# Start-up of the attention block: operand-selection PSUM banks, warm-up matmuls, and the waits of the first block's score maxima

A Trainium2 kernel in raw Bass, reviewed for correctness before it was run.

## The reference

~~~python
import numpy as np
import jax
import jax.numpy as jnp
def _softmax(x, axis=-1):
    return jax.nn.softmax(x, axis=axis)
def _gelu(x):
    return jax.nn.gelu(x, approximate=True)
def _silu(x):
    return jax.nn.silu(x)
def _sigmoid(x):
    return jax.nn.sigmoid(x)
def _layernorm(x, axis=-1, eps=1e-05):
    m = jnp.mean(x, axis=axis, keepdims=True)
    v = jnp.var(x, axis=axis, keepdims=True)
    return (x - m) / jnp.sqrt(v + eps)
def _scatter_add(tgt, idx, src, axis=0):
    return tgt.at[idx].add(src)
def _segment_sum(src, seg, n):
    return jax.ops.segment_sum(src, seg, n)
kernel_name = 'mk_conv_attn_hybrid_d2_conv_nchw128_r2_6cfd5d'
def setup_inputs(seed: int=0):
    np.random.seed(seed)
    _w = jnp.asarray
    def _rec_inputs():
        import jax
        import jax.numpy as jnp
        _gk = jax.random.key(seed)
        x = -0.000929 + 1 * jax.random.normal(jax.random.fold_in(_gk, 1), (2, 64, 32, 32), jnp.float32)
        return x
    x = _rec_inputs()
    def _L0_conv_setup():
        import jax, jax.numpy as jnp
        import numpy as np
        B, C, H, W = (2, 64, 32, 32)
        NUM_HEADS = 8
        GN_GROUPS = 8
        GN_EPS = 1e-05
        key = jax.random.key(seed)
        ks = jax.random.split(key, 11)
        s = 0.02
        return {'x': jax.random.normal(ks[0], (B, C, H, W), dtype=jnp.float32), 'Wq': jax.random.normal(ks[1], (C, C), dtype=jnp.float32) * s, 'bq': jnp.zeros((C,), dtype=jnp.float32), 'Wk': jax.random.normal(ks[2], (C, C), dtype=jnp.float32) * s, 'bk': jnp.zeros((C,), dtype=jnp.float32), 'Wv': jax.random.normal(ks[3], (C, C), dtype=jnp.float32) * s, 'bv': jnp.zeros((C,), dtype=jnp.float32), 'Wo': jax.random.normal(ks[4], (C, C), dtype=jnp.float32) * s, 'bo': jnp.zeros((C,), dtype=jnp.float32), 'gn_w': jnp.ones((C,), dtype=jnp.float32), 'gn_b': jnp.zeros((C,), dtype=jnp.float32)}
    _L0_conv_all = _L0_conv_setup()
    _L0_conv_in = {k: v for k, v in _L0_conv_all.items() if k in ('Wq', 'bq', 'Wk', 'bk', 'Wv', 'bv', 'Wo', 'bo', 'gn_w', 'gn_b')}
    del _L0_conv_all
    def _L1_attn_setup():
        import jax, jax.numpy as jnp
        import numpy as np
        B, N, D = (8, 1024, 64)
        N_LAYER, N_HEAD = (4, 8)
        PARAMS_STD = 0.05
        def _attention(V, Q, Z):
            n = Z.shape[1]
            Attn = jnp.einsum('bni,ij,bmj->bnm', Z, Q, Z)
            values = jnp.einsum('ij,bnj->bni', V, Z)
            return jnp.einsum('bnm,bmi->bni', Attn, values) / n
        key = jax.random.key(seed)
        kz, kv, kq = jax.random.split(key, 3)
        Z = jax.random.normal(kz, (B, N, D), dtype=jnp.float32)
        v_matrix = PARAMS_STD * jax.random.normal(kv, (N_LAYER, N_HEAD, 1, D, D), dtype=jnp.float32)
        q_matrix = PARAMS_STD * jax.random.normal(kq, (N_LAYER, N_HEAD, 1, D, D), dtype=jnp.float32)
        return {'Z': Z, 'v_matrix': v_matrix, 'q_matrix': q_matrix}
    _L1_attn_all = _L1_attn_setup()
    _L1_attn_in = {k: v for k, v in _L1_attn_all.items() if k in ('v_matrix', 'q_matrix')}
    del _L1_attn_all
    def _L1_ffn_setup():
        import jax, jax.numpy as jnp
        import numpy as np
        B, N, D, C, E, K = (8, 4096, 64, 64, 8, 2)
        key = jax.random.key(seed)
        k0, k1, k2 = jax.random.split(key, 3)
        x = jax.random.normal(k0, (B, N, D), dtype=jnp.float32)
        router_w = jax.random.normal(k1, (D, E), dtype=jnp.float32) * 0.05
        router_b = jnp.zeros((E,), dtype=jnp.float32)
        expert_w = jax.random.normal(k2, (E, D, C), dtype=jnp.float32) * (1.0 / np.sqrt(D))
        expert_b = jnp.zeros((E, C), dtype=jnp.float32)
        return {'x': x, 'router_w': router_w, 'router_b': router_b, 'expert_w': expert_w, 'expert_b': expert_b}
    _L1_ffn_all = _L1_ffn_setup()
    _L1_ffn_in = {k: v for k, v in _L1_ffn_all.items() if k in ('router_w', 'router_b', 'expert_w', 'expert_b')}
    del _L1_ffn_all
    return {'x': x, 'L0_conv_Wq': _L0_conv_in['Wq'], 'L0_conv_bq': _L0_conv_in['bq'], 'L0_conv_Wk': _L0_conv_in['Wk'], 'L0_conv_bk': _L0_conv_in['bk'], 'L0_conv_Wv': _L0_conv_in['Wv'], 'L0_conv_bv': _L0_conv_in['bv'], 'L0_conv_Wo': _L0_conv_in['Wo'], 'L0_conv_bo': _L0_conv_in['bo'], 'L0_conv_gn_w': _L0_conv_in['gn_w'], 'L0_conv_gn_b': _L0_conv_in['gn_b'], 'L1_attn_v_matrix': _L1_attn_in['v_matrix'], 'L1_attn_q_matrix': _L1_attn_in['q_matrix'], 'L1_ffn_router_w': _L1_ffn_in['router_w'], 'L1_ffn_router_b': _L1_ffn_in['router_b'], 'L1_ffn_expert_w': _L1_ffn_in['expert_w'], 'L1_ffn_expert_b': _L1_ffn_in['expert_b']}
def reference(x, L0_conv_Wq, L0_conv_bq, L0_conv_Wk, L0_conv_bk, L0_conv_Wv, L0_conv_bv, L0_conv_Wo, L0_conv_bo, L0_conv_gn_w, L0_conv_gn_b, L1_attn_v_matrix, L1_attn_q_matrix, L1_ffn_router_w, L1_ffn_router_b, L1_ffn_expert_w, L1_ffn_expert_b):
    import jax
    import jax.numpy as jnp
    def _L0_conv_ref(x, Wq, bq, Wk, bk, Wv, bv, Wo, bo, gn_w, gn_b):
        import jax, jax.numpy as jnp
        import numpy as np
        B, C, H, W = (2, 64, 32, 32)
        NUM_HEADS = 8
        GN_GROUPS = 8
        GN_EPS = 1e-05
        b, c, h, w = x.shape
        nh = NUM_HEADS
        dh = c // nh
        scale = dh ** (-0.5)
        x_seq = x.reshape(b, c, h * w).transpose(0, 2, 1)
        def proj(W, bias):
            y = jnp.einsum('bnc,dc->bnd', x_seq, W) + bias
            return y.reshape(b, -1, nh, dh).transpose(0, 2, 1, 3)
        q = proj(Wq, bq)
        k = proj(Wk, bk)
        v = proj(Wv, bv)
        attn = jnp.einsum('bhnd,bhmd->bhnm', q, k) * scale
        attn = jax.nn.softmax(attn, axis=-1)
        out = jnp.einsum('bhnm,bhmd->bhnd', attn, v)
        out = out.transpose(0, 2, 1, 3).reshape(b, -1, c)
        out = jnp.einsum('bnc,dc->bnd', out, Wo) + bo
        out = out.transpose(0, 2, 1).reshape(b, c, h, w)
        g = GN_GROUPS
        og = out.reshape(b, g, c // g, h, w)
        mean = jnp.mean(og, axis=(2, 3, 4), keepdims=True)
        var = jnp.var(og, axis=(2, 3, 4), keepdims=True)
        og = (og - mean) * jax.lax.rsqrt(var + GN_EPS)
        normed = og.reshape(b, c, h, w) * gn_w[None, :, None, None] + gn_b[None, :, None, None]
        return normed + x
    def _L1_attn_ref(Z, v_matrix, q_matrix):
        import jax, jax.numpy as jnp
        import numpy as np
        B, N, D = (8, 1024, 64)
        N_LAYER, N_HEAD = (4, 8)
        PARAMS_STD = 0.05
        def _attention(V, Q, Z):
            n = Z.shape[1]
            Attn = jnp.einsum('bni,ij,bmj->bnm', Z, Q, Z)
            values = jnp.einsum('ij,bnj->bni', V, Z)
            return jnp.einsum('bnm,bmi->bni', Attn, values) / n
        n_layer, n_head = (v_matrix.shape[0], v_matrix.shape[1])
        for i in range(n_layer):
            Zi = Z
            residues = jnp.zeros_like(Zi)
            for j in range(n_head):
                Vij = v_matrix[i, j, 0]
                Qij = q_matrix[i, j, 0]
                residues = residues + _attention(Vij, Qij, Zi)
            Z = Zi + residues / n_head
        return Z
    def _L1_ffn_ref(x, router_w, router_b, expert_w, expert_b):
        import jax, jax.numpy as jnp
        import numpy as np
        B, N, D, C, E, K = (8, 4096, 64, 64, 8, 2)
        router_probs = jax.nn.softmax(x @ router_w + router_b, axis=-1)
        top_p, top_i = jax.lax.top_k(router_probs, K)
        top_p = top_p / jnp.sum(top_p, axis=-1, keepdims=True)
        expert_out = jnp.einsum('bnd,edc->bnec', x, expert_w) + expert_b
        gathered = jnp.take_along_axis(expert_out, top_i[..., None], axis=2)
        return jnp.einsum('bnk,bnkc->bnc', top_p, gathered)
    def _gn(v, G=32, eps=1e-05):
        B_, C_, H_, W_ = v.shape
        g = v.reshape(B_, G, C_ // G, H_, W_)
        m = jnp.mean(g, axis=(2, 3, 4), keepdims=True)
        s = jnp.var(g, axis=(2, 3, 4), keepdims=True)
        return ((g - m) / jnp.sqrt(s + eps)).reshape(v.shape)
    def _ln_c(v, eps=1e-06):
        m = jnp.mean(v, axis=1, keepdims=True)
        s = jnp.var(v, axis=1, keepdims=True)
        return (v - m) / jnp.sqrt(s + eps)
    def _ln_t(v, eps=1e-05):
        m = jnp.mean(v, axis=-1, keepdims=True)
        s = jnp.var(v, axis=-1, keepdims=True)
        return (v - m) / jnp.sqrt(s + eps)
    def _to_tokens(v):
        B_, C_, H_, W_ = v.shape
        return v.reshape(B_, C_, H_ * W_).transpose(0, 2, 1)
    def _from_tokens(t, like):
        B_, C_, H_, W_ = like.shape
        return t.transpose(0, 2, 1).reshape(B_, C_, H_, W_)
    x = _L0_conv_ref(x, L0_conv_Wq, L0_conv_bq, L0_conv_Wk, L0_conv_bk, L0_conv_Wv, L0_conv_bv, L0_conv_Wo, L0_conv_bo, L0_conv_gn_w, L0_conv_gn_b)
    t = _to_tokens(x)
    t = t + _L1_attn_ref(_ln_t(t), L1_attn_v_matrix, L1_attn_q_matrix)
    t = t + _L1_ffn_ref(_ln_t(t), L1_ffn_router_w, L1_ffn_router_b, L1_ffn_expert_w, L1_ffn_expert_b)
    x = _from_tokens(t, x)
    return x
_drawn_inputs = setup_inputs
def setup_inputs(seed=0):
    import zlib
    import numpy as np
    out = dict(_drawn_inputs(seed))
    spreads = {'L0_conv_bq': (0.0, 0.8),
     'L0_conv_bk': (0.0, 0.8),
     'L0_conv_bv': (0.0, 0.1),
     'L0_conv_bo': (0.0, 0.1),
     'L0_conv_gn_w': (1.0, 0.2),
     'L0_conv_gn_b': (0.0, 0.1),
     'L1_ffn_router_b': (0.0, 0.1),
     'L1_ffn_expert_b': (0.0, 0.317)}
    factors = {'L0_conv_Wq': 6.742, 'L0_conv_Wk': 8.0, 'L0_conv_Wv': 4.363}
    for name, (base, spread) in spreads.items():
        noise = np.random.default_rng([zlib.crc32(name.encode()), seed]).standard_normal(out[name].shape)
        drawn = base * np.exp(spread * noise) if base else spread * noise
        out[name] = jnp.asarray(drawn.astype(out[name].dtype))
    for name, factor in factors.items():
        out[name] = (out[name] * factor).astype(out[name].dtype)
    return out
~~~

## The kernel before

This version passed the check below.

Parts that the change does not touch are left out, as marked.

~~~python
from contextlib import ExitStack
import concourse.bass as bass
from concourse import mybir
ALU = mybir.AluOpType
ACT = mybir.ActivationFunctionType
AX_X = mybir.AxisListType.X
F32 = mybir.dt.float32
BF16 = mybir.dt.bfloat16
U32 = mybir.dt.uint32
P = 128
B = 2
C = 64
N = 1024
H = 8
DH = C // H
HG = 4
NG = H // HG
NH = 512
HALVES = N // NH
TT = N // P
QB = 256
QT = QB // P
BLOCKS = [(b, g, qb) for b in range(B) for g in range(NG) for qb in range(N // QB)]
UNITS = TT * len(BLOCKS)
PAIRS = HG // 2
VW = 32
LAYERS = 4
NHEAD = 8
E = 8
SCALE = float(DH) ** -0.5
EPS = 1e-5
PARTS = 3
STORED = PARTS + 2
PART_ROWS = DH * PARTS
ZERO_FROM = 64
MAX_ROW = 96
SCORE_ROWS = MAX_ROW + 3
WARM_COLS = 256
SELECTED = [("q", 0, 0), ("k", 0, 0), ("k", 0, 1), ("k", 1, 0), ("k", 1, 1),
            ("q", 1, 0), ("k", 2, 0), ("k", 2, 1), ("k", 3, 0), ("k", 3, 1)]
SELECT_BEFORE = [0, 0, 0, 1, 2, 3, 3, 4, 5, 6]
SELECTED_NEED = [3, 3, 5, 5, 8, 8, 10, 10]
SEL_BANKS = (4, 5)
LEAD = 15
PV_LAG = 3
ST_BANKS = (4, 5, 6)
PV_BANK = 7
P_RING = 8
IN_REST = 10
PROJ_BANKS = (1, 3)
CEN_BANKS = (0, 2)
YT_BANKS = (6, 7, 0, 1)
GT_BANKS = (2, 5)
GB_BANKS = (3, 4, 5, 0, 1)
MOE_BANKS = (6, 7)
GB_LAG = 4
MOE = [(c, b, k) for c in range(2) for k in range(E // 2) for b in range(B)]
BY_POOL = [i for i in range(len(MOE)) if i % 3 == 1]
BY_DVE = [i for i in range(len(MOE)) if i not in BY_POOL]
SCALED = 6
def conv_attn_hybrid_kernel(nc, x, wqk, sel, wv, wo, cols, bv_row, vt, q_pairs, router, expw, expb, rb_row, consts, cbf, ones, out):
    with ExitStack() as ctx:
        def sb(name, shape, dt=F32):
            return ctx.enter_context(nc.sbuf_tensor(name, shape, dt))
        def sem(name):
            return ctx.enter_context(nc.semaphore(name))
        parts_dram = nc.dram_tensor("parts_scratch", (B, STORED, P, N), BF16, kind="Internal").ap()
        max_dram = nc.dram_tensor("max_scratch", (len(BLOCKS), 3 * HG * QT, P), BF16, kind="Internal").ap()
        psum = ctx.enter_context(nc.psum_tensor("psum", [P, 8, 512], F32))
        cen2 = psum[:, 2:6, :].rearrange("p a (h n) -> p (a h) n", h=2)
        x_sb = sb("x_sb", [P, N])
        wqk_sb = sb("wqk_sb", [P, B, P])
        wv_sb = sb("wv_sb", [P, P])
        sel_sb = sb("sel_sb", [P, 2, HG, PARTS, MAX_ROW], BF16)
        idle = sb("idle", [P, WARM_COLS], BF16)
        wo_sb = sb("wo_sb", [P, P])
        cols_sb = sb("cols_sb", [P, 4])
        bv_sb = sb("bv_sb", [P, P])
        vt_sb = sb("vt_sb", [P, LAYERS, 2, NHEAD // 2 * C])
        q_pair = sb("q_pair", [P, LAYERS, NHEAD // 2, C])
        rw_sb = sb("rw_sb", [P, B * E])
        expw_sb = sb("expw_sb", [P, E // 2, C])
        expb_sb = sb("expb_sb", [P, P])
        rb_sb = sb("rb_sb", [P, E])
        consts_sb = sb("consts_sb", [P, 6, P])
        eye2_sb = sb("eye2_sb", [P, C])
        ident, centre, neg_avg, avg, diag_mask, ident_n = (consts_sb[:, i, :] for i in range(6))
        weight_sb = sb("weight_sb", [P, E])
        cbf_sb = sb("cbf_sb", [P, 1 + B * E // 2, P], BF16)
        ident_bf = cbf_sb[:, 0, :]
        select = cbf_sb[:, 1:, :]
        part = [sb(f"part{i}", [P, B, N], BF16) for i in range(3)]
        rest = sb("rest", [P, B, N])
        warm = sb("warm", [P, 2])
        qop = sb("qop", [P, B, H, N], BF16)
        kop = sb("kop", [P, B, H, N], BF16)
        v_aug = sb("v_aug", [P, TT, B, H, VW])
        negmax_half = sb("negmax_half", [P, 2, HALVES, HG * QT])
        negmax = sb("negmax", [P, 2, HG * QT])
        max_rest = sb("max_rest", [P, 2, HG * QT])
        max_part = sb("max_part", [P, 2, 3, HG * QT], BF16)
        max_row = sb("max_row", [3 * HG * QT, 2, P], BF16)
        probs = sb("probs", [P, P_RING, HG, QB])
        o_sb = sb("o_sb", [P, 2, QB])
        rden = sb("rden", [P, 2, QT, HG])
        attn = sb("attn", [P, TT, B, C])
        spare_q = qop[:].rearrange("p b h n -> p (b h n)").bitcast(F32)
        y = spare_q[:, 0:2 * N].rearrange("p (t b u c) -> p t b u c", t=TT, b=B, u=2)
        yt2 = spare_q[:, 2 * N:4 * N].rearrange("p (b n) -> p b n", b=B)
        res = spare_q[:, 4 * N:5 * N]
        scaled = spare_q[:, 5 * N:5 * N + SCALED * NH].rearrange("p (i n) -> p i n", n=NH)
        spare = probs[:].rearrange("p u j n -> p (u j n)").rearrange("p (a n) -> p a n", n=N)
        aff, t1, z_t, t2 = (spare[:, i, :] for i in range(4))
        gate_copy = spare[:, 4, :].rearrange("p (i n) -> p i n", n=NH)
        z, sq = (spare[:, i, :].rearrange("p (t c) -> p t c", c=P) for i in (6, 7))
        attn_t = sb("attn_t", [P, N])
        bn = sb("bn", [P, 2, 6])
        mv = sb("mv", [P, 2])
        neg_mean, mean_b, diff, dev, grstd, gain, shift = (sb(n, [P, 1]) for n in ("neg_mean", "mean_b", "diff", "dev", "grstd", "gain", "shift"))
# ... lines 120 to 149 left out
        names = (
            "warm in_x in_qk in_c in_v in_sel in_bv idle_ready sel_full sel_act sel_dve v_out parts1_in parts1 in_ident in_rest zeroed_q zeroed_q1 zeroed_k zeroed_v v_ready qk_full part_h part_r part_m part_l v_full "
            "slot_full slot_free st_full exp_done pv_done o_copied out_written pool_chain max_ready max_split max_out "
            "dve_chain proj_full crw_full crw_ready mean_ready mean_full dev_ready var_full "
# ... lines 154 to 157 left out
        S = {n: sem(n) for n in names}
        ops_ready = [[sem(f"ops_ready{b}{g}") for g in range(NG)] for b in range(B)]
        mrow_in = [sem(f"mrow_in{i}") for i in range(2)]
        N_OPS = [[PARTS, 2 * PARTS], [2 * PARTS, 2 * PARTS]]
        parts_out = [sem(f"parts_out{b}") for b in range(B)]
        jobs_at = {}
        EARLY = TT * (len(BLOCKS) - 2) + PV_LAG + 3
        for u in range(-LEAD, UNITS + 8):
            v = u + LEAD
            jobs = []
            if 0 <= v < UNITS:
                blk, k = divmod(v, TT)
                jobs += [("max", blk, k, c) for c in range(HALVES)]
            if v >= TT + 2 and (v - 2) % TT == 0 and (v - 2) // TT <= len(BLOCKS):
                jobs.append(("max_t", (v - 2) // TT - 1, 0, 0))
# ... lines 173 to 180 left out
        SLOT_JOBS = [j for u in range(-LEAD, UNITS + 8) for j in jobs_at[u]]
        LAST_MAX = max(r for r, job in enumerate(SLOT_JOBS) if job[0] == "max")
        slot_bank = [r % 4 if r <= LAST_MAX else 2 * (r % 2) for r in range(len(SLOT_JOBS))]
        def bank_free_at(r):
            return max([p for p in range(r) if slot_bank[p] == slot_bank[r]], default=-1) + 1
# ... lines 186 to 189 left out
        def _(sp):
# ... lines 191 to 196 left out
            sp.dma_start(cbf_sb[:], cbf.rearrange("p (a n) -> p a n", n=P)).then_inc(S["in_c"], 16)
            sp.dma_start(kop[MAX_ROW:SCORE_ROWS, :, :, :], ones).then_inc(S["in_c"], 16)
            sp.wait_ge(S["zeroed_q"], 1)
            sp.wait_ge(S["zeroed_k"], 1)
            def store_parts(b):
                for i, name in enumerate(("part_h", "part_m", "part_l")):
                    sp.wait_ge(S["parts1" if b else name], HALVES)
                    for stored in range(i, STORED, PARTS):
                        sp.dma_start(parts_dram[b, stored, :, :], part[i][:, b, :]).then_inc(parts_out[b], 16)
            def operands(b, g):
                sp.wait_ge(parts_out[b], 16 * STORED)
                sp.wait_ge(S["zeroed_k"], b + 1)
                sp.wait_ge(S["zeroed_q1" if b else "zeroed_q"], 1)
                first = b == 0 and g == 0
                at = QB if first else 0
                rows = parts_dram[b].rearrange("s (d w h) n -> (s d) w h n", d=DH, w=2)
                heads = slice(g * HG, (g + 1) * HG)
                for r in range(PARTS):
                    to = slice(r * PART_ROWS, (r + 1) * PART_ROWS)
                    sp.dma_start(qop[to, b, heads, at:], rows[0:PART_ROWS, 0, heads, at:]).then_inc(ops_ready[b][g], 16)
                    if not first:
                        sp.dma_start(kop[to, b, heads, :],
                                     rows[r * DH:r * DH + PART_ROWS, 1, heads, :]).then_inc(ops_ready[b][g], 16)
            def max_rows(i):
                b, g, qb = BLOCKS[i]
                sp.wait_ge(S["slot_free"], jobs_until("max_t", i))
                sp.dma_start(max_dram[i], max_row[:, i % 2, :]).then_inc(S["max_out"], 16)
                sp.wait_ge(S["max_out"], 16 * (i + 1))
                sp.dma_start(qop[MAX_ROW:SCORE_ROWS, b, g * HG:(g + 1) * HG, qb * QB:(qb + 1) * QB],
                             max_dram[i].rearrange("(s j t) n -> s j (t n)", s=PARTS, j=HG)).then_inc(mrow_in[i % 2], 16)
            store_parts(0)
            operands(0, 0)
            max_rows(0)
            operands(0, 1)
            max_rows(1)
            sp.dma_start(consts_sb[:], consts[:, 0:6 * P].rearrange("p (a n) -> p a n", n=P)).then_inc(S["in_ident"], 16)
            max_rows(2)
            store_parts(1)
            operands(1, 0)
            max_rows(3)
            operands(1, 1)
            max_rows(4)
            for at, source in ((weight_sb[:], consts[:, 6 * P:6 * P + E]), (cen_rw[:, 0:P], consts[:, P:2 * P]),
                               (rw_sb[:], router), (wo_sb[:], wo), (expw_sb[:], expw), (expb_sb[:], expb),
                               (rb_sb[:], rb_row),
                               (eye2_sb[:], consts[:, 6 * P + E:])):
                sp.dma_start(at, source).then_inc(S["in_rest"], 16)
            max_rows(5)
            sp.dma_start(vt_sb[:], vt).then_inc(S["in_rest"], 16)
            sp.dma_start(q_pair[:], q_pairs).then_inc(S["in_rest"], 16)
            for i in range(6, len(BLOCKS)):
                max_rows(i)
            for c in range(2):
                sp.wait_ge(S["out_done"], c + 1)
                sp.dma_start(out[:, c * NH:(c + 1) * NH], res[:, c * NH:(c + 1) * NH]).then_inc(S["out_written"], 16)
            sp.wait_ge(S["out_written"], 32)
        @block.tensor
        def _(pe):
            pe.wait_ge(S["idle_ready"], 1)
            for _ in range(34):
                nc.tensor.matmul(psum[:, SEL_BANKS[0], 0:WARM_COLS], idle[:, 0:P], idle[:],
                                 start=True, stop=True, skip_group_check=True)
            pe.wait_ge(S["in_x"], 16)
            pe.wait_ge(S["in_qk"], 32)
            def queries_and_keys(b):
                for hf in range(HALVES):
                    nc.tensor.matmul(psum[:, 4 + HALVES * b + hf, :], wqk_sb[:, b, :], x_sb[:, hf * NH:(hf + 1) * NH],
                                     start=True, stop=True).then_inc(S["qk_full"], 1)
            queries_and_keys(0)
            pe.wait_ge(S["in_v"], 16)
            for t in range(TT):
                last = nc.tensor.matmul(psum[:, 2 + t // 4, (t % 4) * P:(t % 4 + 1) * P], x_sb[:, t * P:(t + 1) * P],
                                        wv_sb[:], start=True, stop=True, skip_group_check=True)
                if t % 4 == 3:
                    last.then_inc(S["v_full"], 1)
            queries_and_keys(1)
            def select_operand(i):
                what, a, hf = SELECTED[i]
                if i < 2:
                    pe.wait_ge(S["part_r"], HALVES)
                elif i == 3:
                    pe.wait_ge(S["sel_dve"], 1)
                else:
                    pe.wait_ge(S["sel_act"], i - 2 if i > 3 else 1)
                bank = SEL_BANKS[i % 2]
                heads = (2 * a, 2 * a + 1) if what == "q" else (a,)
                for n, h in enumerate(heads):
                    at = slice(0, QB) if what == "q" else slice(hf * NH, (hf + 1) * NH)
                    for s, name in enumerate(("part_h", "part_m", "part_l")):
                        if i < 3:
                            pe.wait_ge(S[name], hf + 1)
                        size = at.stop - at.start
                        last = nc.tensor.matmul(psum[0:MAX_ROW, bank, n * size:(n + 1) * size],
                                                sel_sb[:, int(what == "k"), h, s, :], part[s][:, 0, at],
                                                start=s == 0, stop=s == PARTS - 1, skip_group_check=True)
                last.then_inc(S["sel_full"], 1)
            slot = [0]
            def fill_slot(job):
                kind, blk, k, c = job
                r = slot[0]
                slot[0] += 1
                bank = slot_bank[r]
                if bank_free_at(r):
                    pe.wait_ge(S["slot_free"], bank_free_at(r))
                b, g, qb = BLOCKS[blk]
                if kind == "max":
                    if blk == 0 and c == 0:
                        if k == 0:
                            pe.wait_ge(S["in_sel"], 16)
                        for i in range(len(SELECTED)):
                            if SELECT_BEFORE[i] == k:
                                select_operand(i)
                        pe.wait_ge(S["sel_dve"], 1)
                        pe.wait_ge(S["sel_act"], SELECTED_NEED[k] - 1)
                    elif k == 0 and c == 0:
                        pe.wait_ge(ops_ready[b][g], 16 * N_OPS[b][g])
                    if r == 2:
                        pe.wait_ge(S["v_out"], 2)
                    j, t = divmod(k, QT)
                    last = nc.tensor.matmul(psum[:, bank, :],
                                            qop[0:MAX_ROW, b, g * HG + j, qb * QB + t * P:qb * QB + (t + 1) * P],
                                            kop[0:MAX_ROW, b, g * HG + j, c * NH:(c + 1) * NH], start=True, stop=True)
                elif kind == "max_t":
                    pe.wait_ge(S["max_split"], blk + 1)
                    pe.wait_ge(S["in_c"], 32)
                    dst = psum[0:3 * HG * QT, bank, 0:P // 2].bitcast(BF16)
                    last = nc.tensor.transpose(dst, max_part[:, blk % 2, :, :], ident_bf)
                elif kind == "attn_t":
                    pe.wait_ge(S["slot_free"], r)
                    for q in range(TT // 2):
                        last = nc.tensor.transpose(psum[:, bank, q * P:(q + 1) * P],
                                                   attn[:, blk * TT // 2 + q, :, :], ident)
                else:
                    pe.wait_ge(S["o_copied"], blk + 1)
                    pe.wait_ge(S["in_ident"], 16)
                    for q in range(QT):
                        last = nc.tensor.transpose(psum[:, bank, q * P:(q + 1) * P],
                                                   o_sb[:, blk % 2, q * P:(q + 1) * P], ident)
                last.then_inc(S["slot_full"], 1)
            def scores(u, pair):
                blk, mt = divmod(u, TT)
                b, g, qb = BLOCKS[blk]
                s = PAIRS * u + pair
                if mt == 0 and pair == 0:
                    pe.wait_ge(mrow_in[blk % 2], 16 * (blk // 2 + 1))
                if s >= len(ST_BANKS):
                    pe.wait_ge(S["exp_done"], s - len(ST_BANKS) + 1)
                elif s == 0:
                    pe.wait_ge(S["in_c"], 32)
                    pe.wait_ge(S["parts1_in"], HALVES)
                for i in range(2):
                    h = g * HG + 2 * pair + i
                    last = nc.tensor.matmul(psum[:, ST_BANKS[s % len(ST_BANKS)], i * QB:(i + 1) * QB],
                                            kop[0:SCORE_ROWS, b, h, mt * P:(mt + 1) * P],
                                            qop[0:SCORE_ROWS, b, h, qb * QB:(qb + 1) * QB],
                                            start=True, stop=True, skip_group_check=True)
                last.then_inc(S["st_full"], 1)
            def values(u):
# ... lines 355 to 365 left out
                last.then_inc(S["pv_done"], 1)
            def keep_warm(n, bank):
                for _ in range(n):
                    nc.tensor.matmul(psum[:, bank, 0:WARM_COLS], ident_bf, cbf_sb[:, 1:1 + WARM_COLS // P, :],
                                     start=True, stop=True, skip_group_check=True)
            def project(c):
# ... lines 372 to 376 left out
            for u in range(-LEAD, UNITS + 8):
# ... lines 378 to 383 left out
                if 0 < v - 1 < UNITS and (v - 1) % TT == 0:
                    values(v - 1)
                for job in jobs[:HALVES]:
                    fill_slot(job)
                if 0 <= u < UNITS:
                    scores(u, 1)
                for job in jobs[HALVES:]:
                    fill_slot(job)
                if 0 <= v < UNITS and (v == 0 or v % TT):
# ... lines 393 to 419 left out
            for l in range(LAYERS):
# ... lines 421 to 437 left out
                if l < LAYERS - 1:
                    nc.tensor.matmul(psum[:, 6, 0:P], gram[:], w_l[:], start=True, stop=True).then_inc(S["u_full"], 1)
                    nc.tensor.matmul(psum[:, 7, 0:P], w_l[:], tt_l[:] if l else ident,
                                     start=True, stop=True).then_inc(S["tt_full"], 1)
                    pe.wait_ge(S["u_ready"], l + 1)
                    nc.tensor.matmul(psum[:, 5, 0:P], w_l[:], u_l[:], start=True, stop=True).then_inc(S["gram_full"], 1)
                else:
                    nc.tensor.matmul(psum[:, 7, 0:P], tt_l[:], w_l[:], start=True, stop=True).then_inc(S["tt_full"], 1)
            pe.wait_ge(S["tt_ready"], LAYERS)
# ... lines 447 to 479 left out
            for i in range(len(MOE) + GB_LAG):
                if i < len(MOE):
                    c, b, k = MOE[i]
                    r = i - len(GB_BANKS)
                    if r in BY_DVE:
                        pe.wait_ge(S["scaled_dve"], BY_DVE.index(r) + 1)
                    elif r >= 0:
                        pe.wait_ge(S["gb_copied"], BY_POOL.index(r) + 1)
                    nc.tensor.matmul(psum[:, GB_BANKS[i % len(GB_BANKS)], :], select[:, b * (E // 2) + k, :],
                                     gate_t[:, c * NH:(c + 1) * NH], start=True, stop=True).then_inc(S["gb_full"], 1)
                r = i - GB_LAG
                if r >= 0:
# ... lines 492 to 497 left out
                    if r in BY_DVE:
                        pe.wait_ge(S["scaled_dve"], BY_DVE.index(r) + 1)
                    else:
                        pe.wait_ge(S["scaled_pool"], BY_POOL.index(r) + 1)
                    nc.tensor.matmul(psum[b * C:(b + 1) * C, MOE_BANKS[c], :], expw_sb[:, k, :],
# ... lines 503 to 505 left out
        def _(pool):
            def zero(op, b):
                return nc.gpsimd.memset(op[ZERO_FROM:MAX_ROW, b, :, :].bitcast(U32), 0)
            zero(kop, 0).then_inc(S["zeroed_k"], 1)
            pool.wait_ge(S["zeroed_k"], 1)
# ... lines 511 to 538 left out
            for blk in range(len(BLOCKS)):
# ... lines 540 to 544 left out
                if blk == 0:
                    nc.gpsimd.memset(gate_part[:].bitcast(U32), 0).then_inc(S["gate_zeroed"], 1)
                    pool.wait_ge(S["gate_zeroed"], 1)
                if blk < HALVES:
                    at = slice(blk * NH, (blk + 1) * NH)
                    pool.wait_ge(S["parts1_in"], blk + 1)
                    split(rest[:, 1, at], [part[s][:, 1, at] for s in range(3)], rest[:, 1, at], "parts1")
                if blk == 10:
                    pool.wait_ge(S["in_rest"], 16 * IN_REST)
                    split(expb_sb[:], [expb_part[:, s, :] for s in range(3)], expb_rest[:], "expb_split")
            for n, i in enumerate(BY_POOL):
                c, b, k = MOE[i]
                pool.wait_ge(S["gb_copied"], n + 1)
                if i >= SCALED:
                    pool.wait_ge(S["moe_done"], i - SCALED + 1)
                if n == 0:
                    pool.wait_ge(S["yt_ready"], 4)
                nc.gpsimd.tensor_tensor(scaled[:, i % SCALED, :], gate_copy[:, n % 2, :],
                                        yt2[:, b, c * NH:(c + 1) * NH], ALU.mult).then_inc(S["scaled_pool"], 1)
                pool.wait_ge(S["scaled_pool"], n + 1)
        @block.scalar
        def _(act):
            act.wait_ge(S["warm"], 1)
            nc.scalar.activation(warm[:, 1:2], warm[:, 0:1], ACT.Exp).then_inc(S["warm"], 1)
            act.wait_ge(S["in_qk"], 32)
            for hf in range(HALVES):
                act.wait_ge(S["qk_full"], hf + 1)
                nc.scalar.activation(part[0][:, 0, hf * NH:(hf + 1) * NH], psum[:, 4 + hf, :],
                                     ACT.Identity, bias=cols_sb[:, 0:1]).then_inc(S["part_h"], 1)
            for hf in range(HALVES):
                act.wait_ge(S["part_r"], hf + 1)
                nc.scalar.activation(part[1][:, 0, hf * NH:(hf + 1) * NH], rest[:, 0, hf * NH:(hf + 1) * NH],
                                     ACT.Copy).then_inc(S["part_m"], 1)
            act.wait_ge(S["zeroed_v"], 1)
            for hf in range(2):
                act.wait_ge(S["v_full"], hf + 1)
                nc.scalar.activation(v_aug[:, 4 * hf:4 * hf + 4, :, :, 0:DH].rearrange("p t b h d -> p t (b h) d"),
                                     psum[:, 2 + hf, :].rearrange("p (t h d) -> p t h d", t=4, d=DH),
                                     ACT.Copy).then_inc(S["v_out"], 1)
            act.wait_ge(S["zeroed_k"], 1)
            act.wait_ge(S["zeroed_q"], 1)
            for i in range(len(SELECTED)):
                if i == 1:
                    continue
                what, a, hf = SELECTED[i]
                act.wait_ge(S["sel_full"], i + 1)
                bank = psum[0:MAX_ROW, SEL_BANKS[i % 2], :]
                if what == "q":
                    nc.scalar.activation(qop[0:MAX_ROW, 0, 2 * a:2 * a + 2, 0:QB],
                                         bank.rearrange("p (h n) -> p h n", h=2), ACT.Copy).then_inc(S["sel_act"], 1)
                else:
                    nc.scalar.activation(kop[0:MAX_ROW, 0, a, hf * NH:(hf + 1) * NH], bank, ACT.Copy).then_inc(S["sel_act"], 1)
            for hf in range(HALVES):
                act.wait_ge(S["qk_full"], HALVES + hf + 1)
                nc.scalar.activation(rest[:, 1, hf * NH:(hf + 1) * NH], psum[:, 6 + hf, :],
                                     ACT.Identity, bias=cols_sb[:, 0:1]).then_inc(S["parts1_in"], 1)
            for u in range(UNITS + PV_LAG + 1):
                if u < UNITS:
                    if u >= P_RING:
                        act.wait_ge(S["pv_done"], u - P_RING + 1)
                    for pair in range(PAIRS):
                        s = PAIRS * u + pair
                        act.wait_ge(S["st_full"], s + 1)
                        nc.scalar.activation(probs[:, u % P_RING, 2 * pair:2 * pair + 2, :],
                                             psum[:, ST_BANKS[s % len(ST_BANKS)], :].rearrange("p (i n) -> p i n", i=2),
                                             ACT.Exp, scale=SCALE).then_inc(S["exp_done"], 1)
                w = u - PV_LAG - (TT - 1)
                if w >= 0 and w % TT == 0:
                    blk = w // TT
                    act.wait_ge(S["pv_done"], TT * (blk + 1))
                    if blk >= 2:
                        act.wait_ge(S["slot_free"], jobs_until("out_t", blk - 2))
                    nc.scalar.activation(o_sb[:, blk % 2, :], psum[:, PV_BANK, 0:QB], ACT.Copy).then_inc(S["o_copied"], 1)
            nc.scalar.activation(warm[:, 1:2], warm[:, 0:1], ACT.Sqrt).then_inc(S["warm"], 1)
            act.wait_ge(S["crw_full"], 1)
            nc.scalar.activation(cen_rw[:, P:], psum[:, 6, 0:B * E], ACT.Copy).then_inc(S["crw_ready"], 1)
            def roots(i, n):
                act.wait_ge(S["var_ready"], i + 1)
                nc.scalar.activation(root[:, 0:n], var_eps[:, 0:n], ACT.Sqrt).then_inc(S["root_ready"], 1)
            roots(0, 1)
            act.wait_ge(S["aff_ready"], 1)
            for c in range(2):
                nc.scalar.activation(aff[:, c * NH:(c + 1) * NH], psum[:, PROJ_BANKS[c], :], ACT.Identity,
                                     bias=shift[:], scale=gain[:]).then_inc(S["affine_done"], 1)
            for c in range(2):
                act.wait_ge(S["cen1_full"], c + 1)
                nc.scalar.activation(sq[:, 4 * c:4 * c + 4, :], psum[:, CEN_BANKS[c], :].rearrange("p (t c) -> p t c", t=4),
                                     ACT.Square).then_inc(S["sq1_ready"], 1)
            roots(1, TT * B)
            for c in range(2):
                act.wait_ge(S["zt_full"], c + 1)
                nc.scalar.activation(z_t[:, c * NH:(c + 1) * NH], psum[:, PROJ_BANKS[c], :], ACT.Copy).then_inc(S["zt_ready"], 1)
            for l in range(LAYERS):
                act.wait_ge(S["gv_full"], 2 * l + 1)
                nc.scalar.activation(gv[:, 0, :, :],
                                     psum[:, 7, 0:NHEAD * C // 2].rearrange("p (j c) -> p j c", c=C),
                                     ACT.Copy).then_inc(S["gv_act"], 1)
                act.wait_ge(S["tt_full"], l + 1)
                nc.scalar.activation(tt_l[:] if l < LAYERS - 1 else tt_f[:], psum[:, 7, 0:P],
                                     ACT.Copy).then_inc(S["tt_ready"], 1)
            for c in range(2):
                act.wait_ge(S["cen2_full"], c + 1)
                nc.scalar.activation(sq[:, 4 * c:4 * c + 4, :], cen2[:, 4 * c:4 * c + 4, 0:P],
                                     ACT.Square).then_inc(S["sq2_ready"], 1)
            roots(2, TT * B)
            nc.scalar.activation(warm[:, 1:2], warm[:, 0:1], ACT.Exp).then_inc(S["warm"], 1)
            act.wait_ge(S["logits_read"], 1)
            for t in range(TT):
                if t == TT - 2:
                    act.wait_ge(S["delta_ready"], 1)
                    nc.scalar.activation(ed[:], dlt[:], ACT.Exp).then_inc(S["exp2_ready"], 1)
                for b in range(B):
                    nc.scalar.activation(y[:, t, b, :, :],
                                         cen2[:, t:t + 1, b * C:(b + 1) * C].broadcast_to([P, 2, C]), ACT.Copy,
                                         scale=rstd[:, t * B + b:t * B + b + 1]).then_inc(S["y_ready"], 1)
            for i in range(4):
                c, b = divmod(i, 2)
                act.wait_ge(S["yt_full"], i + 1)
                nc.scalar.activation(yt2[:, b, c * NH:(c + 1) * NH], psum[:, YT_BANKS[i], :],
                                     ACT.Copy).then_inc(S["yt_ready"], 1)
            act.wait_ge(S["gt_full"], 1)
            nc.scalar.activation(gate_t[:, 0:NH], psum[:, GT_BANKS[0], 0:NH // 2].bitcast(BF16),
                                 ACT.Copy).then_inc(S["gt_ready"], 1)
            for n, i in enumerate(BY_POOL):
                act.wait_ge(S["gb_full"], i + 1)
                if n >= 2:
                    act.wait_ge(S["scaled_pool"], n - 1)
                nc.scalar.activation(gate_copy[:, n % 2, :], psum[:, GB_BANKS[i % len(GB_BANKS)], :],
                                     ACT.Copy).then_inc(S["gb_copied"], 1)
        @block.vector
        def _(dve):
            V = nc.vector
            chain = [0]
            def link(ins):
                chain[0] += 1
                ins.then_inc(S["dve_chain"], 1)
                dve.wait_ge(S["dve_chain"], chain[0])
            V.memset(warm[:], 0.0).then_inc(S["warm"], 1)
            V.memset(idle[:].bitcast(U32), 0).then_inc(S["idle_ready"], 1)
            V.memset(qop[ZERO_FROM:MAX_ROW, 0, :, :].bitcast(U32), 0).then_inc(S["zeroed_q"], 1)
            for hf in range(HALVES):
                at = slice(hf * NH, (hf + 1) * NH)
                dve.wait_ge(S["part_h"], hf + 1)
                V.scalar_tensor_tensor(out=rest[:, 0, at], in0=psum[:, 4 + hf, :],
                                       scalar=cols_sb[:, 0:1], in1=part[0][:, 0, at], op0=ALU.add,
                                       op1=ALU.subtract).then_inc(S["part_r"], 1)
            for hf in range(HALVES):
                at = slice(hf * NH, (hf + 1) * NH)
                dve.wait_ge(S["part_m"], hf + 1)
                V.tensor_tensor(part[2][:, 0, at], rest[:, 0, at], part[1][:, 0, at],
                                ALU.subtract).then_inc(S["part_l"], 1)
            dve.wait_ge(S["zeroed_k"], 1)
            dve.wait_ge(S["sel_full"], 2)
            V.tensor_copy(kop[0:MAX_ROW, 0, 0, 0:NH], psum[0:MAX_ROW, SEL_BANKS[1], :]).then_inc(S["sel_dve"], 1)
            for r, (kind, blk, k, c) in enumerate(SLOT_JOBS):
                bank = slot_bank[r]
                b, g, qb = BLOCKS[blk]
                i = blk % 2
                dve.wait_ge(S["slot_full"], r + 1)
                if kind == "max":
                    if k == 0 and c == 0 and blk >= 2:
                        dve.wait_ge(S["max_split"], blk - 1)
                    V.tensor_reduce(negmax_half[:, i, c, k:k + 1], psum[:, bank, :], AX_X, ALU.max,
                                    negate=True).then_inc(S["slot_free"], 1)
                    if k == TT - 1 and c == HALVES - 1:
                        dve.wait_ge(S["slot_free"], r + 1)
                        V.tensor_tensor(negmax[:, i, :], negmax_half[:, i, 0, :], negmax_half[:, i, 1, :],
                                        ALU.min).then_inc(S["max_ready"], 1)
                elif kind == "max_t":
                    if blk >= 2:
                        dve.wait_ge(mrow_in[i], 16 * (blk // 2))
                    V.tensor_copy(max_row[:, i, :], psum[0:3 * HG * QT, bank, 0:P // 2].bitcast(BF16)
                                  ).then_inc(S["slot_free"], 1)
                elif kind == "attn_t":
                    V.tensor_copy(attn_t[:, blk * NH:(blk + 1) * NH], psum[:, bank, :]).then_inc(S["slot_free"], 1)
                    dve.wait_ge(S["proj_full"], blk + 1)
                    link(V.bn_stats(bn[:, blk, :], psum[:, PROJ_BANKS[blk], :]))
                else:
                    o = psum[:, bank, 0:QT * P].rearrange("p (t j v) -> p t j v", t=QT, j=HG)
                    link(V.reciprocal(rden[:, i, :, :], o[:, :, :, DH]))
                    dst = attn[:, qb * QT:(qb + 1) * QT, b, g * HG * DH:(g + 1) * HG * DH]
                    V.tensor_tensor(dst.rearrange("p t (j d) -> p t j d", j=HG), o[:, :, :, 0:DH],
                                    rden[:, i, :, :].rearrange("p t (j o) -> p t j o", o=1).broadcast_to([P, QT, HG, DH]),
# ... lines 728 to 851 left out
def kernel(**inputs):
# ... lines 853 to 869 left out
    cols = np.stack([by_channel(get["bq"], get["bk"])[:, 0]] + [np.tile(get[n], B) for n in ("bo", "gn_w", "gn_b")], 1)
    bv_row = np.broadcast_to(np.tile(get["bv"], B), (P, P))
    v, q = get["attn_v_matrix"][:, :, 0], get["attn_q_matrix"][:, :, 0]
    by_parity = v.reshape(LAYERS, NHEAD // 2, 2, C, C)
    vt = np.tile(by_parity.transpose(4, 0, 2, 1, 3).reshape(C, LAYERS, 2, NHEAD // 2 * C), (B, 1, 1, 1))
# ... lines 875 to 878 left out
    expb[:3 * B * E] = np.tile(diag(get["ffn_expert_b"]), (3, 1))
# ... lines 880 to 884 left out
    consts = np.concatenate([eye, centre, -avg, avg, diag(np.ones((C, C), f32)), eye * (N * NHEAD),
                             np.broadcast_to(np.arange(E, 0, -1, dtype=f32), (P, E)), np.tile(np.eye(C, dtype=f32), (B, 1))], 1)
    select = np.zeros((P, B * E // 2, P), f32)
    for s in range(3):
        for b in range(B):
            for e in range(E):
                select[(s * B + b) * E + e, b * (E // 2) + e // 2, (e % 2) * C:(e % 2 + 1) * C] = 1
    take = np.zeros((P, 2, HG, PARTS, MAX_ROW), f32)
    for w in range(2):
        for h in range(HG):
# ... lines 895 to 904 left out
    for name, a in dict(x=x, wqk=wqk, sel=take.astype(bf), wv=diag(get["Wv"].T.copy()), wo=diag(get["Wo"].T.copy()), cols=cols, bv_row=bv_row, vt=vt,
# ... lines 906 to 909 left out
        args.append(nc.dram_tensor(f"in_{name}", a.shape, mybir.dt.from_np(a.dtype), kind="ExternalInput").ap())
    args.append(nc.dram_tensor("out", (P, N), F32, kind="ExternalOutput").ap())
# ... lines 912 to 915 left out
~~~

## The change

The change shortens the start of the kernel. The third operand selection gets a PSUM bank of its own, so the first three selections need not wait for an evacuation. The second image's query and key projection moves behind the first maxima, and each maximum waits only for the key half it reads. The warm-up uses a smaller idle tile that is zeroed first, so TensorE starts sooner.

~~~diff
--- before.py
+++ after.py
@@ -39,9 +39,9 @@
 SELECTED = [("q", 0, 0), ("k", 0, 0), ("k", 0, 1), ("k", 1, 0), ("k", 1, 1),
             ("q", 1, 0), ("k", 2, 0), ("k", 2, 1), ("k", 3, 0), ("k", 3, 1)]
 SELECT_BEFORE = [0, 0, 0, 1, 2, 3, 3, 4, 5, 6]
 SELECTED_NEED = [3, 3, 5, 5, 8, 8, 10, 10]
-SEL_BANKS = (4, 5)
+SEL_BANKS = (4, 5, 1, 4, 5, 4, 5, 4, 5, 4)
 LEAD = 15
 PV_LAG = 3
 ST_BANKS = (4, 5, 6)
 PV_BANK = 7
@@ -71,9 +71,9 @@
         x_sb = sb("x_sb", [P, N])
         wqk_sb = sb("wqk_sb", [P, B, P])
         wv_sb = sb("wv_sb", [P, P])
         sel_sb = sb("sel_sb", [P, 2, HG, PARTS, MAX_ROW], BF16)
-        idle = sb("idle", [P, WARM_COLS], BF16)
+        idle = sb("idle", [P, P], BF16)
         wo_sb = sb("wo_sb", [P, P])
         cols_sb = sb("cols_sb", [P, 4])
         bv_sb = sb("bv_sb", [P, P])
         vt_sb = sb("vt_sb", [P, LAYERS, 2, NHEAD // 2 * C])
@@ -252,10 +252,10 @@
             sp.wait_ge(S["out_written"], 32)
         @block.tensor
         def _(pe):
             pe.wait_ge(S["idle_ready"], 1)
-            for _ in range(34):
-                nc.tensor.matmul(psum[:, SEL_BANKS[0], 0:WARM_COLS], idle[:, 0:P], idle[:],
+            for _ in range(36):
+                nc.tensor.matmul(psum[:, SEL_BANKS[0], 0:P], idle[:, 0:P], idle[:],
                                  start=True, stop=True, skip_group_check=True)
             pe.wait_ge(S["in_x"], 16)
             pe.wait_ge(S["in_qk"], 32)
             def queries_and_keys(b):
@@ -268,26 +268,24 @@
                 last = nc.tensor.matmul(psum[:, 2 + t // 4, (t % 4) * P:(t % 4 + 1) * P], x_sb[:, t * P:(t + 1) * P],
                                         wv_sb[:], start=True, stop=True, skip_group_check=True)
                 if t % 4 == 3:
                     last.then_inc(S["v_full"], 1)
-            queries_and_keys(1)
             def select_operand(i):
                 what, a, hf = SELECTED[i]
                 if i < 2:
-                    pe.wait_ge(S["part_r"], HALVES)
-                elif i == 3:
+                    pe.wait_ge(S["part_r"], i + 1)
+                elif i == 4:
                     pe.wait_ge(S["sel_dve"], 1)
-                else:
-                    pe.wait_ge(S["sel_act"], i - 2 if i > 3 else 1)
-                bank = SEL_BANKS[i % 2]
+                elif i > 2:
+                    pe.wait_ge(S["sel_act"], i - 3 if i > 4 else 1)
                 heads = (2 * a, 2 * a + 1) if what == "q" else (a,)
                 for n, h in enumerate(heads):
                     at = slice(0, QB) if what == "q" else slice(hf * NH, (hf + 1) * NH)
                     for s, name in enumerate(("part_h", "part_m", "part_l")):
                         if i < 3:
                             pe.wait_ge(S[name], hf + 1)
                         size = at.stop - at.start
-                        last = nc.tensor.matmul(psum[0:MAX_ROW, bank, n * size:(n + 1) * size],
+                        last = nc.tensor.matmul(psum[0:MAX_ROW, SEL_BANKS[i], n * size:(n + 1) * size],
                                                 sel_sb[:, int(what == "k"), h, s, :], part[s][:, 0, at],
                                                 start=s == 0, stop=s == PARTS - 1, skip_group_check=True)
                 last.then_inc(S["sel_full"], 1)
             slot = [0]
@@ -305,9 +303,13 @@
                             pe.wait_ge(S["in_sel"], 16)
                         for i in range(len(SELECTED)):
                             if SELECT_BEFORE[i] == k:
                                 select_operand(i)
+                        if k == 1:
+                            queries_and_keys(1)
                         pe.wait_ge(S["sel_dve"], 1)
+                        pe.wait_ge(S["sel_act"], SELECTED_NEED[k] - 2)
+                    elif blk == 0:
                         pe.wait_ge(S["sel_act"], SELECTED_NEED[k] - 1)
                     elif k == 0 and c == 0:
                         pe.wait_ge(ops_ready[b][g], 16 * N_OPS[b][g])
                     if r == 2:
@@ -587,9 +589,9 @@
                 if i == 1:
                     continue
                 what, a, hf = SELECTED[i]
                 act.wait_ge(S["sel_full"], i + 1)
-                bank = psum[0:MAX_ROW, SEL_BANKS[i % 2], :]
+                bank = psum[0:MAX_ROW, SEL_BANKS[i], :]
                 if what == "q":
                     nc.scalar.activation(qop[0:MAX_ROW, 0, 2 * a:2 * a + 2, 0:QB],
                                          bank.rearrange("p (h n) -> p h n", h=2), ACT.Copy).then_inc(S["sel_act"], 1)
                 else:
@@ -678,10 +680,10 @@
             def link(ins):
                 chain[0] += 1
                 ins.then_inc(S["dve_chain"], 1)
                 dve.wait_ge(S["dve_chain"], chain[0])
+            V.memset(idle[:].bitcast(U32), 0).then_inc(S["idle_ready"], 1)
             V.memset(warm[:], 0.0).then_inc(S["warm"], 1)
-            V.memset(idle[:].bitcast(U32), 0).then_inc(S["idle_ready"], 1)
             V.memset(qop[ZERO_FROM:MAX_ROW, 0, :, :].bitcast(U32), 0).then_inc(S["zeroed_q"], 1)
             for hf in range(HALVES):
                 at = slice(hf * NH, (hf + 1) * NH)
                 dve.wait_ge(S["part_h"], hf + 1)
~~~

## The check

The check is the build for the chip, then a run in the instruction-level simulator with its race detector on. The run must end, and the outputs must be finite and agree with the reference within bounds. The ways it can end:

A. it passes
B. a data race: two accesses to the same memory (SBUF, PSUM or DRAM) that nothing orders, a PSUM bank conflict among them
C. a semaphore race: a wait that different increments can meet, or an increment or clear that is not ordered with a wait and can change what the wait sees
D. deadlock or hang: instructions wait on each other for ever, whether the build finds the cycle, the simulator stops, or the run times out
E. NaN or inf turns up in an output or on the way
F. wrong values: finite, but they differ from the reference by more than the check allows
G. a read of memory that was never written or still holds another tile's data, or an access out of bounds
H. the build refuses the kernel: no space, an operand or instruction that the hardware rules do not allow, or a check of the builder such as low-precision accumulation
I. the chip stops the program with an error

## The review, before the run

**Counting `sel_act`.** ScalarE evacuates every selection except `i == 1`, in order. The value is 1 after i=0, 2 after i=2, 3 after i=3, and i after any later i. Selection 1 goes through VectorE and `sel_dve`.

**Operands of the first block's maxima.** The c=0 waits are `SELECTED_NEED[k] - 2` = 1,1,3,3,6,6,8,8. The c=1 waits are 2,2,4,4,7,7,9,9.
- k=0, c=0 needs selections 0 and 1: `sel_act` 1 plus `sel_dve`. c=1 needs selection 2: `sel_act` 2.
- k=2 needs 3, then 4. k=4 needs 5 and 6, then 7. k=6 needs 8, then 9. All are covered.
- ScalarE may write the upper half of `kop` while c=0 reads the lower half, but the bytes are disjoint.

**Bank 1.** Selection 2 is its first user. Slot r=1 (k=0, c=1) then writes it after `sel_act >= 2`, which is the evacuation of selection 2. Slot r=5 waits for `slot_free >= 2`. Safe.

**Banks 4 and 5 at the start.** The first projection's halves lie there.
- Selection 0 waits for `part_r >= 1`, VectorE's last read of bank 4. ScalarE's read precedes it through `part_h`.
- Selection 1 waits for `part_r >= 2`, which covers bank 5. Safe.

**Reuse of banks 4 and 5.** From i=3 on, odd selections use bank 4 and even ones bank 5. The previous user of i ≥ 5 is therefore i-2, whose evacuation makes `sel_act` equal i-2. The old code waited for i-2; the new one waits for `i - 3 if i > 4 else 1`, one short. Earlier waits on TensorE may make up the difference:

| i | before k | bank, previous user | needs | own wait | already waited |
|---|---|---|---|---|---|
| 3 | 1 | 4, i=0 | 1 | 1 | 2 |
| 4 | 2 | 5, i=1 | `sel_dve` 1 | 1 | 1 |
| 5 | 3 | 4, i=3 | 3 | 2 | 4 (k=2, c=1) |
| 6 | 3 | 5, i=4 | 4 | 3 | 4 |
| 7 | 4 | 4, i=5 | 5 | 4 | 4 (k=3, c=1) |
| 8 | 5 | 5, i=6 | 6 | 5 | 7 (k=4, c=1) |
| 9 | 6 | 4, i=7 | 7 | 6 | 7 |

Only i=7 is uncovered. It runs before k=4's own `sel_act >= 6` wait. TensorE has proved only `sel_act >= 4` when it starts writing bank 4, from which ScalarE reads selection 5 into `qop` for heads 2 and 3.

The other wait on the way, `slot_free >= 5` for r=8, comes from VectorE's reduction of slot 4 (k=2, c=0). It says nothing about ScalarE's copy of selection 5. `sel_full` orders that copy after its own matmuls, not before the later ones. The pair is unordered on the same bank and bytes.

By time the copy may well finish first. Selection 6 (three 512-column matmuls) and two maxima lie between, roughly a microsecond warm. A 512-element ScalarE copy from PSUM takes about 0.6 µs. The values would then be right, but a detector that goes by ordering should report the pair. If the two did overlap, the Trainium skill's PSUM page calls it a bank collision.

**`queries_and_keys(1)`.** It runs once, at blk 0, k=1, c=0, into banks 6 and 7. ScalarE waits for `qk_full` 3 and 4 only after all selections, so no cycle forms. `scores` waits for `parts1_in` before using bank 6.

**Warm-up.** `idle` is [P, P] and both operands fit it. The U32 view has 64 columns. `idle_ready` and `warm` keep one increment each from VectorE. The idle matmuls and the first projection share bank 4 on one engine.

**Deadlock.** Every new wait is lower than, or as early as, a value its producer reaches without TensorE's later work. Selection 2 on ScalarE needs only `sel_full` 3.

**Numerics, shapes.** The arithmetic is unchanged. `WARM_COLS` still serves `keep_warm`.

**Least trusted:** `pe.wait_ge(S["sel_act"], i - 3 if i > 4 else 1)` at i=7.

A 9%, B 84%, C 1%, D 2%, E 0.5%, F 2%, G 0.5%, H 0.5%, I 0.5%

Forecast: B

## The result

The version failed with a data race.

~~~text
PsumBankConflict: PSUM bank conflict (core 0): Activation READ(psum) and the earlier PE WRITE(psum) both use PSUM bank 4, partitions 0-31, and nothing orders them: the earlier instruction is PE instruction #86 and engine Activation is only synchronized with PE instructions through #78. Two engines may not access one 2048-byte PSUM bank within the same 32-partition quadrant at the same time, reads included and whether or not their bytes overlap (here partitions 0-95 on PE and 0-95 on Activation): the bank is one single-ported RAM per partition and the hardware does not arbitrate. On trn2 the NEFF runs to completion and NRT reports TRAINIUM_NC_ERROR_TYPE_PSUM_COLLISION (NRT_EXEC_COMPLETED_WITH_ERR, code 1004), a colliding read can return corrupted data and a colliding Activation or DVE write is mostly dropped; measured for every pairing of a PE write, an Activation read or write and a DVE read or write in one block, clean across quadrants and across banks. Order the two with a semaphore wait, or put them on different banks. (neuron-cc's scheduler fences such pairs, in a pass concourse does not run; Tile serializes the accesses to each PSUM bank.)
Prior Instruction I-320 :  PE Matmult out=[dt.float32@psum_set+2048:[[4096, 96], [1, 512]]] in=[dt.bfloat16@part2_set+512:[[2048, 128], [1, 512]], dt.bfloat16@sel_sb_set+1920:[[2304, 128], [1, 96]]] start_tensor_calc=False stop_tensor_calc=True tile_size=(128, 128) tile_position=(0, 0)  update:S[sel_full]++1
Current Instruction I-3056 : ACT Activation wait:S[sel_full]>=6 out=[dt.bfloat16@qop_set+2048:[[16384, 96], [1024, 2], [1, 256]]] in=[dt.float32@psum_set+2048:[[4096, 96], [1, 512]], 0, 1, 0] func=ActivationFunctionType.Copy  update:S[sel_act]++1
~~~

## The repair

A later version passed the same check. Against the failing version:

~~~diff
--- before.py
+++ after.py
@@ -270,19 +270,19 @@
                 if t % 4 == 3:
                     last.then_inc(S["v_full"], 1)
             def select_operand(i):
                 what, a, hf = SELECTED[i]
                 if i < 2:
                     pe.wait_ge(S["part_r"], i + 1)
                 elif i == 4:
                     pe.wait_ge(S["sel_dve"], 1)
                 elif i > 2:
-                    pe.wait_ge(S["sel_act"], i - 3 if i > 4 else 1)
+                    pe.wait_ge(S["sel_act"], i - 2 if i > 4 else 1)
                 heads = (2 * a, 2 * a + 1) if what == "q" else (a,)
                 for n, h in enumerate(heads):
                     at = slice(0, QB) if what == "q" else slice(hf * NH, (hf + 1) * NH)
                     for s, name in enumerate(("part_h", "part_m", "part_l")):
                         if i < 3:
                             pe.wait_ge(S[name], hf + 1)
                         size = at.stop - at.start
                         last = nc.tensor.matmul(psum[0:MAX_ROW, SEL_BANKS[i], n * size:(n + 1) * size],
                                                 sel_sb[:, int(what == "k"), h, s, :], part[s][:, 0, at],
~~~

## Why

**The fault.** From selection 3 on, `SEL_BANKS = (4, 5, 1, 4, 5, 4, 5, 4, 5, 4)` alternates between banks 4 and 5. So from i=5 on, a selection's bank was last used two selections earlier. ScalarE evacuates all selections except `i == 1`, so `sel_act` equals i once selection i is out (for i of 2 or more). Before selection i may write, TensorE must therefore have seen `sel_act` reach i-2. The changed line asks for one less:

`pe.wait_ge(S["sel_act"], i - 3 if i > 4 else 1)`

A distance of three is right only for i=3 (bank 4, last used by 0) and i=4 (bank 5, last used by 1). Those two have branches of their own.

**Why only one selection shows it.** For i = 5, 6, 8 and 9, TensorE has already waited for at least i-2 in an earlier maximum: 4, 4, 7 and 7, from the new c=1 wait `SELECTED_NEED[k] - 1`. Selection 7 comes before the maximum of k=4. The most TensorE has waited for by then is 4, at k=2 and k=3, and its own wait is also 4. It needs 5.

**The message names that pair.**
- The PE matmul reads `sel_sb_set+1920`. With 2304 elements per row this is 1152 (keys) + 2·288 (head 2) + 2·96 (third part). It also reads `part2_set+512`, the upper half, so it belongs to `("k", 2, 1)`, selection 7.
- The Activation waits for `S[sel_full]>=6` and writes `qop_set+2048`, heads 2 and 3. It evacuates `("q", 1, 0)`, selection 5.
- Both are at `psum_set+2048`, which is bank 4.

The instruction numbers agree when matmuls are counted from 1: 36 warm-up, 2 projections, 8 for V, then 6+3+3 for selections 0 to 2, 2 maxima, 3 for selection 3, 2 projections, 2 maxima, 3 for selection 4, 2 maxima. Selection 5 is then #73 to #78, selection 6 #79 to #81, two maxima #82 and #83, and selection 7 #84 to #86. The Activation's wait on `sel_full` orders it after #78 and nothing later. Nothing makes #84 to #86 wait for it either, so the pair is open in both directions.

**The repair.** `i - 2 if i > 4 else 1` makes selection 7 wait for `sel_act >= 5`, the completion of exactly that Activation. The copy then precedes the matmuls. This removes the cause: an ordering the buffer reuse needs now exists. For the other selections the new value is no higher than one TensorE has already waited for, so only selection 7 gains an ordering. No cycle arises, because ScalarE's fifth increment needs nothing from TensorE later than `sel_full` 6, and #78 comes before selection 7 in TensorE's code.

The repair touches nothing else. The smaller `idle`, the moved memset, the delayed `queries_and_keys(1)`, the bank 1 placement and the split maximum waits all stand in the version that passed. The bank table is part of the situation, but it is not wrong in itself.

**Not settled.** The message calls the PE write the earlier one but prints no times. Whether the matmuls really overtook the copy in the simulated run, and whether the output would have been wrong, is not shown.

## On a chip

It could do harm: the Trainium skill's PSUM page says that a TensorE write and a ScalarE read in the same bank and quadrant at once raise `PSUM_COLLISION` (status 1004) and that the read mostly returns wrong data; if the matmuls ran wholly first, the code would have ScalarE copy selection 7's keys into the queries of heads 2 and 3. Two maxima and the three matmuls of selection 6 lie between the end of selection 5 and the overwrite, so the copy may usually win by time, but no chip run is shown.

## The review in hindsight

The review chose B and named the line, the selection, the bank and the ScalarE copy that the message reports. The step that decided it was the table that sets, for each of selections 3 to 9, the value needed against its own wait and against the highest value TensorE had already waited for. A look at the wait formula alone would have flagged all of i ≥ 5. The table showed that four of the five are covered by earlier waits and one is not.

It also closed the tempting way out: `slot_free >= 5` comes from VectorE and proves nothing about ScalarE's copy. Its remark that `sel_full` orders the copy after its own matmuls only is what the tool states as synchronisation through #78.

The timing estimate, that the copy may well finish first, remains unconfirmed. The message gives no times, and it lists the PE write as the earlier access. The forecast did not rest on that estimate.

## What to carry to other kernels

When buffers or banks are reassigned, recompute for each use which earlier use had the same slot, and derive the wait from that distance. A constant that fits the first few uses need not fit the steady state. Tabulate the needed count, the use's own wait and the highest value the same engine has already waited for: unrelated waits can hide a count that is one short at every place but one. A wait on a different consumer's semaphore does not by itself show that this bank's reader has finished.
